# A change to a kernel

A Trainium2 kernel in Tile. Each change is traced through the code before it is run; then its result is given, and at the end why.

## The kernel

This version passes the check below. Lines that stand in the diff are not repeated here, as marked.

~~~python
from contextlib import ExitStack
import concourse.bass as bass
import concourse.tile as tile
from concourse import mybir
from concourse._compat import with_exitstack
from concourse.masks import make_identity
F32 = mybir.dt.float32
F16 = mybir.dt.float16
BF16 = mybir.dt.bfloat16
I32 = mybir.dt.int32
AF = mybir.ActivationFunctionType
ALU = mybir.AluOpType
AX = mybir.AxisListType
NEG_SLOPE = 0.2
EPS_DEN = 1e-16
EPS_LN = 1e-5
NO_EDGE = -1e30
@with_exitstack
def kernel_body(
    ctx: ExitStack,
    tc: tile.TileContext,
    x: bass.AP,
    src: bass.AP,
    dst: bass.AP,
    w1: bass.AP,
    a_src1: bass.AP,
    a_dst1: bass.AP,
    b1: bass.AP,
    w2: bass.AP,
    a_src2: bass.AP,
    a_dst2: bass.AP,
    b2: bass.AP,
    out: bass.AP,
):
    nc = tc.nc
    P = 128
    N, D = x.shape
    H = a_src1.shape[0]
    E = src.shape[0]
    NT = N // P
    DC = D // P
    HALF = D // 2
    EC = E // P
    EH = EC // 2
    HK = DC // 2
    HN = N // 2
    L, R = slice(0, HALF), slice(HALF, D)
    assert N == NT * P and NT == 4 and D == DC * P and E == EC * P and EC == 2 * EH and EH <= P
    assert N <= 512 and HALF <= 512 and DC == 2 * HK
    const = ctx.enter_context(tc.tile_pool(name="const", bufs=1))
    keep = ctx.enter_context(tc.tile_pool(name="keep", bufs=1))
# ... lines 52 to 64 stand in the diff
        t_ = hpool.tile([P, NT, D], F32, name="hs")
        for t in range(NT):
            nc.sync.dma_start(t_[:, t, :], x[t * P:(t + 1) * P, :])
        return t_
    W1, W2, A = {}, {}, {}
    def load_w(W, h, slot, m):
        W[h] = []
        for r in range(2):
            w = wpool.tile([P, HK, D], F32, name=f"{slot}{r}")
            for k in range(r * HK, (r + 1) * HK):
                nc.sync.dma_start(w[:, k - r * HK, :], m[k * P:(k + 1) * P, :])
            W[h].append(w)
        t1 = wpool.tile([P, HK, HALF], F32, name=f"{slot}t1")
        upper = m[:HK * P, :].rearrange("(k p) d -> p k d", p=P)
        nc.sync.dma_start(t1, upper[:, :, L])
        nc.gpsimd.dma_start(t1, upper[:, :, R], accum_op=ALU.add)
        W[h].append(t1)
        def rest():
            nc.gpsimd.dma_start(W[h][0][:, :, R], m[HK * P:, R].rearrange("(k p) d -> p k d", p=P),
                                accum_op=ALU.add)
        return rest
    def load_w1(h, slot="w1"):
        return load_w(W1, h, slot, w1[:, h * D:(h + 1) * D])
    def load_w2(h, slot="w2"):
        return load_w(W2, h, slot, w2[h * D:(h + 1) * D, :])
# ... lines 90 to 96 stand in the diff
    W1[0] = [wpool.tile([P, HK, D], F32, name=f"w1{r}") for r in range(2)]
    for tiles, cols in (((2,), L), ((3,), R), ((0, 1), None)):
        for t in tiles:
            nc.scalar.dma_start(x_sb[:, t, :], x[t * P:(t + 1) * P, :])
        if cols is not None:
# ... lines 102 to 115 stand in the diff
    make_identity(nc, ident)
    eps_ln = const.tile([P, 1], F32, name="eps_ln")
    nc.vector.memset(eps_ln, EPS_LN)
    ones = const.tile([P, 1], F32, name="ones")
    nc.vector.memset(ones, 1.0)
    picks = const.tile([P, 2], F32, name="picks")
    for j in range(2):
        nc.vector.tensor_reduce(picks[:, j:j + 1], ident.rearrange("p (j k) -> p k j", k=32)[:, j, :], axis=AX.X,
# ... lines 124 to 132 stand in the diff
            nc.tensor.transpose(psi[:, (2 * j + r) * EH:(2 * j + r + 1) * EH], idx_f[:, j, r, :],
                                ident[:EH, :EH])
    nc.vector.tensor_copy(idx, psi[:, :2 * EC].rearrange("p (j c) -> p j c", j=2))
# ... lines 136 to 142 stand in the diff
            runs.append([c, c])
# ... lines 144 to 152 stand in the diff
                                   accum_out=stray)
    pst = tr.tile([P, 512], F32, name="tr")
    nc.tensor.matmul(pst[:1, :1], stray, ones, start=True, stop=True)
    flag = const.tile([1, 1], I32, name="flag")
    nc.vector.tensor_copy(flag, pst[:1, :1])
    cnt = keep.tile([P, NT, N], F32, name="cnt")
    absent = keep.tile([P, NT, N], BF16, name="absent")
    xT = keep.tile([P, DC, N], F32, name="xT")
    xS = keep.tile([P, 3, HK, HN], F32, name="xS")
    scr = keep.tile([P, D], BF16, name="scr")
    V = keep.tile([P, DC, 2], F32, name="V")
    al2 = keep.tile([P, 2, NT], F32, name="al2")
    own2 = keep.tile([P, NT], F32, name="own2")
    def left(aT, s):
        a11, a12 = aT[:, :HK, :HN], aT[:, HK:, :HN]
        a21, a22 = aT[:, :HK, HN:], aT[:, HK:, HN:]
        tt = nc.vector.tensor_tensor
        return dict(P1=a11, P2=a12, P3=s[:, 2], P4=a22, P5=s[:, 0], P6=s[:, 1], P7=a21), [
            lambda: tt(s[:, 0], a21, a22, op=ALU.subtract),
            lambda: tt(s[:, 1], s[:, 0], a11, op=ALU.subtract),
            lambda: tt(a21, a11, a21, op=ALU.subtract),
            lambda: tt(s[:, 2], a12, s[:, 1], op=ALU.add),
        ]
    def right(W_, slot):
        lo, hi, t1 = W_
        b11, t3, b21, b22 = lo[:, :, L], lo[:, :, R], hi[:, :, L], hi[:, :, R]
        t2, t4 = (wpool.tile([P, HK, HALF], F32, name=f"{slot}t{j}") for j in (2, 4))
        tt = nc.vector.tensor_tensor
        return dict(P1=b11, P2=b21, P3=b22, P4=t4, P5=t1, P6=t2, P7=t3), [
            lambda: tt(t2, t1, b22, op=ALU.add),
            lambda: tt(t4, t2, b21, op=ALU.add),
        ]
    def product(ps, A_, B_, p, i, start):
        for k in range(HK):
            nc.tensor.matmul(ps[:, :HALF], A_[p][:, k, i * P:(i + 1) * P], B_[p][:, k, :],
                             start=start and k == 0, stop=k == HK - 1, skip_group_check=True)
# ... lines 189 to 194 stand in the diff
                                           op1=ALU.mult, accum_out=al[:, t:t + 1])
    def projection(h, XA, B_):
        HS[h] = hs = hpool.tile([P, NT, D], F32, name="hs")
        new_alpha(h)
        bank = {}
        tt = nc.vector.tensor_tensor
        def pair(p, i, start, empty):
            def multiply():
                if start:
                    bank[i] = mm.tile([P, 512], F32, name="mm")
                product(bank[i], XA, B_, p, i, start)
            return multiply, lambda: empty(i, bank[i][:, :HALF])
        steps = [
            ("P1", True, lambda i, ps: nc.scalar.copy(hs[:, 2 + i, L], ps)),
            ("P2", False, lambda i, ps: nc.scalar.copy(hs[:, i, L], ps)),
            ("P6", True, lambda i, ps: tt(hs[:, i, R], hs[:, 2 + i, L], ps, op=ALU.add)),
            ("P7", True, lambda i, ps: tt(hs[:, 2 + i, R], hs[:, i, R], ps, op=ALU.add)),
            ("P4", False, lambda i, ps: tt(hs[:, 2 + i, L], hs[:, i, R], ps, op=ALU.add)),
            ("P5", True, lambda i, ps: tt(hs[:, 2 + i, R], ps, hs[:, 2 + i, R], op=ALU.subtract)),
            ("P3", False, lambda i, ps: tt(hs[:, i, R], ps, hs[:, i, R], op=ALU.subtract)),
        ]
        return [pair(p, i, start, empty) for p, start, empty in steps for i in range(2)]
    def second(h, A_, B_):
        bank = {}
        def pair(p, i, start, acc, new):
            def multiply():
                if start:
                    bank[i] = mm.tile([P, 512], F32, name="mm")
                product(bank[i], A_, B_, p, i, start)
            def empty():
                a, ps = acc(i), bank[i][:, :HALF]
                if new and (h == 0 or h == H - 1 and p == "P1"):
                    nc.vector.tensor_scalar(a, ps, -1.0 if p == "P7" else 1.0, None, op0=ALU.mult)
                else:
                    nc.vector.tensor_tensor(a, a, ps, op=ALU.subtract if p == "P7" else ALU.add)
            return multiply, empty
        steps = [
            ("P1", True, lambda i: u2[:, i, :], True),
            ("P2", False, lambda i: h2[:, i, L], True),
            ("P6", True, lambda i: u2[:, i, :], False),
            ("P7", True, lambda i: h2[:, 2 + i, R], True),
            ("P4", False, lambda i: h2[:, 2 + i, L], True),
            ("P5", True, lambda i: h2[:, 2 + i, R], False),
# ... lines 238 to 243 stand in the diff
            for j, k in enumerate(ks):
                nc.tensor.transpose(ps[:, j * P:(j + 1) * P], x_sb[:, t, k * P:(k + 1) * P], ident)
            nc.scalar.copy(xT[:, ks.start:ks.stop, t * P:(t + 1) * P],
                           ps[:, :len(ks) * P].rearrange("p (k n) -> p k n", n=P))
    b1T = const.tile([P, H * DC], F32, name="b1T")
    nb1T = const.tile([P, H * DC], F32, name="nb1T")
    def counted(t, ps):
        nc.scalar.copy(cnt[:, t, :], ps[:, :N])
        nc.scalar.activation(absent[:, t, :], ps[:, :N], AF.Relu, bias=far, scale=NO_EDGE)
    def whole_projection(h):
        HS[h] = hs = hpool.tile([P, NT, D], F32, name="hs")
        new_alpha(h)
        bank = {}
        def step(t, cols, r):
            def multiply():
                if r == 0:
                    bank[t, cols.start] = mm.tile([P, 512], F32, name="mm")
                ps = bank[t, cols.start][:, :HALF]
                for k in range(HK):
                    nc.tensor.matmul(ps, xT[:, r * HK + k, t * P:(t + 1) * P], W1[h][r][:, k, cols],
                                     start=r == 0 and k == 0, stop=r == 1 and k == HK - 1)
                if r == 1:
                    nc.scalar.copy(hs[:, t, cols], ps)
# ... lines 267 to 273 stand in the diff
            nc.tensor.transpose(BC[h][:, t * P:(t + 1) * P],
                                AL[h][0][:, t:t + 1].to_broadcast([P, P]), ident)
    def lift(h, t):
        q = qpool.tile([P, N], F32, name="q")
# ... lines 278 to 380 stand in the diff
    def rank(q, t):
        nmax = small.tile([P, 1], F32, name="nmax")
        nc.vector.tensor_tensor_reduce(out=q, in0=q, in1=absent[:, t, :], scale=1.0, scalar=-NO_EDGE,
                                       op0=ALU.add, op1=ALU.min, accum_out=nmax)
        nc.scalar.activation(q, q, AF.Exp, bias=nmax, scale=-1.0)
        return q
    def weigh(q, t, scale=True):
        den = small.tile([P, 1], F32, name="den")
        nc.vector.scalar_tensor_tensor(q, q, 1.0, cnt[:, t, :], op0=ALU.mult, op1=ALU.mult,
                                       accum_out=den)
        rden = small.tile([P, 1], F32, name="rden")
        nc.vector.tensor_scalar(rden, den, EPS_DEN, None, op0=ALU.add)
        nc.vector.reciprocal(rden, rden)
        if scale:
            nc.vector.tensor_scalar(q, q, rden, None, op0=ALU.mult)
        return rden
    def turn(q, t):
        ps = tr.tile([P, 512], F32, name="tr")
# ... lines 399 to 416 stand in the diff
        pairs[n][0]()
        if n > 4:
            pairs[n - 1][1]()
# ... lines 420 to 459 stand in the diff
        spread(h + 1)
        pairs[2][0]()
        gsums[2]()
        pairs[3][0]()
        gsums[3]()
        pairs[2][1]()
        pairs[3][1]()
        q = []
        for n in range(2, 7):
            for m, _ in pairs[2 * n:2 * n + 2]:
                m()
            if n < 6:
                q.append(scores(h + 1, n - 2))
            if n > 2:
                weigh(q[n - 3], n - 3)
            for _, e in pairs[2 * n:2 * n + 2]:
                e()
        if h + 2 < H:
            load_w2(h + 1)()
        if h + 2 < H:
            B_, sums = right(W1[h + 2], "w1")
            pairs = projection(h + 2, XA, B_)
            B2, sums2 = right(W2[h + 1], "w2")
            for n in range(14):
# ... lines 484 to 493 stand in the diff
        else:
# ... lines 495 to 508 stand in the diff
        finish.append(aggregate(H - 1, c))
# ... lines 510 to 516 stand in the diff
            sums2.pop(0)()
    rows = tr.tile([P, 512], F32, name="tr")
    nc.vector.memset(rows, 0.0)
    def add_rows(lhsT, rhs, j, cols, start, stop):
        nc.tensor.matmul(rows[32 * j:32 * j + 2, cols], lhsT, rhs, start=start, stop=stop,
                         tile_position=(0, 32 * j), skip_group_check=True)
    every = slice(0, N)
    pairs = second(H - 1, GA, B2)
    pairs[0][0]()
    for c in range(4):
        add_rows(V[:, c, :], gT[:, c, :], c, every, True, c == 3)
    pairs[1][0]()
    pairs[0][1]()
    finish.pop(0)()
    for c in (4, 5):
# ... lines 532 to 538 stand in the diff
    pairs[1][1]()
    pairs[2][0]()
    BC[H] = bc.tile([P, 512], F32, name="bc")
    nc.tensor.matmul(BC[H][:, :N], picks[:, 0:1].to_broadcast([P, P]), row2, start=True, stop=True)
    own = tr.tile([P, 512], F32, name="tr")
    for t in range(NT):
        nc.tensor.matmul(own[:, t:t + 1], row2[:, t * P:(t + 1) * P], picks[:, 1:2], start=True, stop=True)
    gsums[2]()
    pairs[3][0]()
    gsums[3]()
    nc.vector.tensor_copy(own2, own[:, :NT])
    AL[H] = (None, own2)
    pairs[2][1]()
    pairs[3][1]()
    q, rden = [], []
    for n in range(2, 7):
        for m, _ in pairs[2 * n:2 * n + 2]:
# ... lines 556 to 571 stand in the diff
        for g, cols in enumerate((L, R)):
            ps = mm.tile([P, 512], F32, name="mm")
            for s in (2, 3, 0, 1):
                nc.tensor.matmul(ps[:, :HALF], PT[:, s, t * P:(t + 1) * P], h2[:, s, cols],
                                 start=(s == 2), stop=(s == 1))
            if t == g == 0:
                turn(q[3], 3)
# ... lines 579 to 584 stand in the diff
        nc.scalar.activation(rstd, mv[:, 1:2], AF.Sqrt, bias=eps_ln)
        nc.vector.reciprocal(rstd, rstd)
        nc.vector.tensor_scalar(y[:, t, :], y[:, t, :], mv[:, 0:1], rstd, op0=ALU.subtract, op1=ALU.mult)
        nc.sync.dma_start(out[t * P:(t + 1) * P, :], y[:, t, :])
_INS = ['x', 'src', 'dst', 'L0_gnn_W1', 'L0_gnn_a_src1', 'L0_gnn_a_dst1', 'L0_gnn_b1',
        'L0_gnn_W2', 'L0_gnn_a_src2', 'L0_gnn_a_dst2', 'L0_gnn_b2']
_OUTS = [((512, 768), 'float32')]
def kernel(**inputs):
    import numpy as _np
    import concourse.bacc as _bacc
    import concourse.tile as _tile
    from concourse import mybir as _mybir
    from concourse.bass_utils import run_bass_kernel_spmd as _run
    nc = _bacc.Bacc("TRN2", target_bir_lowering=False, num_devices=1)
    arrays, args = {}, []
    for name in _INS:
        a = _np.ascontiguousarray(inputs[name])
        arrays[f"in_{name}_dram"] = a
        args.append(nc.dram_tensor(f"in_{name}_dram", a.shape, _mybir.dt.from_np(a.dtype), kind="ExternalInput").ap())
    for i, (shape, dtype) in enumerate(_OUTS):
        dt = _mybir.dt.from_np(_np.dtype(dtype))
        args.append(nc.dram_tensor(f"out_{i}_dram", shape, dt, kind="ExternalOutput").ap())
    with _tile.TileContext(nc) as tc:
        kernel_body(tc, *args)
    r = _run(nc, [arrays], core_ids=[0])
    got = tuple(r.results[0][f"out_{i}_dram"] for i in range(len(_OUTS)))
    return got[0]
~~~

## The check

Each version is built for the chip and then run in the instruction-level simulator with its race detector on. The run must end, and the outputs must be finite and agree with the reference within bounds. A version can fail by a data race, a semaphore race, a deadlock, NaN or inf, wrong values, a read of memory that it has not written, or a refusal by the build. The simulator fills memory that was never written with NaN and refuses most reads of bytes that still belong to an earlier tile. Tile gives a tile its slot at its first write; tiles of one tag take their slots in the order in which the code first writes them, while other ready work may be reordered; a deadlock over slots is found when the kernel is built.

## Change 1, to the kernel above

~~~diff
--- before.py
+++ after.py
@@ -52,13 +52,16 @@
     wpool = ctx.enter_context(tc.tile_pool(name="weights", bufs=1))
     hpool = ctx.enter_context(tc.tile_pool(name="hpool", bufs=2))
     small = ctx.enter_context(tc.tile_pool(name="small", bufs=4))
+    qpool = ctx.enter_context(tc.tile_pool(name="qpool", bufs=4))
+    counting = ExitStack()
+    ohp = counting.enter_context(tc.tile_pool(name="onehot", bufs=1))
     mm = ctx.enter_context(tc.tile_pool(name="mm", bufs=5, space=bass.MemoryType.PSUM))
     tr = ctx.enter_context(tc.tile_pool(name="tr", bufs=2, space=bass.MemoryType.PSUM))
     bc = ctx.enter_context(tc.tile_pool(name="bc", bufs=1, space=bass.MemoryType.PSUM))
     ctx.enter_context(tc.manual_schedule())
     def row_bcast(ap_row):
         return bass.AP(tensor=ap_row.tensor, offset=ap_row.offset, ap=[[0, P], [1, D]])
-    idx_i = const.tile([EH, 2, 2, P], I32, name="idx_i")
+    idx_i = ohp.tile([EH, 2, 2, P], I32, name="idx_i")
     for j, v in enumerate((dst, src)):
         nc.sync.dma_start(idx_i[:, j], v.rearrange("(r c p) -> c r p", p=P, c=EH))
     def load_x():
@@ -90,7 +93,7 @@
     def load_a(h, a_s, a_d):
         A[h] = []
         for name, a in (("a_s", a_s), ("a_d", a_d)):
-            v = wpool.tile([P, D], F32, name=name, bufs=2)
+            v = wpool.tile([P, D], F32, name=name)
             nc.sync.dma_start(v, row_bcast(a))
             A[h].append(v)
     x_sb = hpool.tile([P, NT, D], F32, name="hs")
@@ -102,14 +105,10 @@
             for r in range(2):
                 nc.sync.dma_start(W1[0][r][:, :, cols],
                                   w1[r * HK * P:(r + 1) * HK * P, cols].rearrange("(k p) d -> p k d", p=P))
-    b1_rows = const.tile([H * DC, P], F32, name="b1_rows")
+    b1_rows = ohp.tile([H * DC, P], F32, name="b1_rows")
     nc.sync.dma_start(b1_rows, b1.rearrange("(j p) -> j p", p=P))
-    load_w1(1, "w2")()
     load_a(0, a_src1[0], a_dst1[0])
-    load_a(1, a_src1[1], a_dst1[1])
-    b2_bc = const.tile([P, D], F32, name="b2_bc")
-    nc.sync.dma_start(b2_bc, row_bcast(b2))
-    nodes = const.tile([P, N], F16, name="nodes")
+    nodes = ohp.tile([P, N], F16, name="nodes")
     nc.gpsimd.iota(nodes, pattern=[[1, N]], base=0, channel_multiplier=0,
                    allow_small_or_imprecise_dtypes=True)
     ident = const.tile([P, P], F32, name="ident")
@@ -124,9 +123,9 @@
                                 op=ALU.add)
     far = const.tile([P, 1], F32, name="far")
     nc.vector.memset(far, -NO_EDGE)
-    idx_f = const.tile([EH, 2, 2, P], F32, name="idx_f")
+    idx_f = ohp.tile([EH, 2, 2, P], F32, name="idx_f")
     nc.vector.tensor_copy(idx_f, idx_i)
-    idx = const.tile([P, 2, EC], F32, name="idx")
+    idx = ohp.tile([P, 2, EC], F32, name="idx")
     psi = tr.tile([P, 512], F32, name="tr")
     for j in range(2):
         for r in range(2):
@@ -136,7 +135,7 @@
     B = 32
     W = 2 * B
     first = [min(max(round(((c + 0.5) * P * N / E) / B - 1), 0), N // B - 2) for c in range(EC)]
-    base = const.tile([P, EC], F32, name="base")
+    base = ohp.tile([P, EC], F32, name="base")
     runs = []
     for c in range(EC):
         if not runs or first[c] != first[runs[-1][0]]:
@@ -144,9 +143,9 @@
         runs[-1][1] = c + 1
     for lo, hi in runs:
         nc.gpsimd.memset(base[:, lo:hi], float(first[lo] * B))
-    rel = const.tile([P, EC], F16, name="rel")
+    rel = ohp.tile([P, EC], F16, name="rel")
     nc.vector.tensor_tensor(rel, idx[:, 0, :], base, op=ALU.subtract)
-    below = const.tile([P, EC], F16, name="below")
+    below = ohp.tile([P, EC], F16, name="below")
     nc.vector.tensor_scalar(below, rel, 0.0, None, op0=ALU.is_lt)
     stray = const.tile([P, 1], F32, name="stray")
     nc.vector.scalar_tensor_tensor(below, rel, float(W), below, op0=ALU.is_ge, op1=ALU.add,
@@ -189,6 +188,10 @@
     HS, AL, BC = {}, {}, {}
     def new_alpha(h):
         AL[h] = (small.tile([P, NT], F32, name="al_s"), small.tile([P, NT], F32, name="al_d"))
+    def half_logits(h, t):
+        return [lambda al=al, a=a, sign=sign: nc.vector.scalar_tensor_tensor(
+            scr, HS[h][:, t, :], sign, a, op0=ALU.mult, op1=ALU.mult, accum_out=al[:, t:t + 1])
+            for al, a, sign in zip(AL[h], A[h], (1.0, -1.0))]
     def logits(h, feats, t):
         for al, a, sign in zip(AL[h], A[h], (1.0, -1.0)):
             nc.vector.scalar_tensor_tensor(scr, feats[:, t, :], sign, a, op0=ALU.mult,
@@ -238,6 +241,7 @@
             ("P3", False, lambda i: h2[:, i, R], True),
         ]
         return [pair(p, i, *rest) for p, *rest in steps for i in range(2)]
+    load_w1(1, "w2")()
     def turn_x(t):
         for ks in (range(4), range(4, DC)):
             ps = mm.tile([P, 512], F32, name="mm")
@@ -267,7 +271,6 @@
             return multiply
         groups = ((2, L), (3, L), (2, R), (3, R), (0, L), (0, R), (1, L), (1, R))
         return [step(t, cols, r) for t, cols in groups for r in range(2)]
-    qpool = ctx.enter_context(tc.tile_pool(name="qpool", bufs=4))
     def spread(h):
         BC[h] = bc.tile([P, 512], F32, name="bc")
         for t in range(NT):
@@ -278,103 +281,104 @@
         nc.scalar.activation(q, BC[h][:, :N], AF.Identity, bias=AL[h][1][:, t:t + 1], scale=-1.0)
         nc.vector.scalar_tensor_tensor(q, q, NEG_SLOPE, q, op0=ALU.mult, op1=ALU.min)
         return q
-    with tc.tile_pool(name="onehot", bufs=4) as ohp:
-        order = []
-        for g in range(NT):
-            rs = [list(range(lo, hi)) for lo, hi in runs if lo * NT // EC == g]
-            while any(rs):
-                order.append([r.pop(0) for r in rs if r])
-        hits = {}
-        for c in range(EC):
-            for k in range(2):
-                hits[first[c] + k] = hits.get(first[c] + k, 0) + 1
-        todo = dict(hits)
-        cps, done = {}, 0
-        od = ohp.tile([P, EC, W], BF16, name="odw", bufs=1)
-        def destinations(lo, hi):
-            hi = min(hi, EC)
-            nc.vector.tensor_tensor(od[:, lo:hi, :],
-                                    rel[:, lo:hi].unsqueeze(2).to_broadcast([P, hi - lo, W]),
-                                    nodes[:, :W].unsqueeze(1).to_broadcast([P, hi - lo, W]),
-                                    op=ALU.is_equal)
-        def sources(wave):
-            hot = {}
+    order = []
+    for g in range(NT):
+        rs = [list(range(lo, hi)) for lo, hi in runs if lo * NT // EC == g]
+        while any(rs):
+            order.append([r.pop(0) for r in rs if r])
+    hits = {}
+    for c in range(EC):
+        for k in range(2):
+            hits[first[c] + k] = hits.get(first[c] + k, 0) + 1
+    todo = dict(hits)
+    cps, done = {}, 0
+    od = ohp.tile([P, EC, W], BF16, name="odw", bufs=1)
+    def destinations(lo, hi):
+        hi = min(hi, EC)
+        nc.vector.tensor_tensor(od[:, lo:hi, :],
+                                rel[:, lo:hi].unsqueeze(2).to_broadcast([P, hi - lo, W]),
+                                nodes[:, :W].unsqueeze(1).to_broadcast([P, hi - lo, W]),
+                                op=ALU.is_equal)
+    def sources(wave):
+        hot = {}
+        for c in wave:
+            hot[c] = ohp.tile([P, N], BF16, name="os", bufs=28)
+            nc.vector.tensor_scalar(hot[c], nodes, idx[:, 1, c:c + 1], None, op0=ALU.is_equal)
+        return hot
+    def count(wave, hot):
+        nonlocal done
+        for k in range(2):
             for c in wave:
-                hot[c] = ohp.tile([P, N], BF16, name="os", bufs=28)
-                nc.vector.tensor_scalar(hot[c], nodes, idx[:, 1, c:c + 1], None, op0=ALU.is_equal)
-            return hot
-        def count(wave, hot):
-            nonlocal done
-            for k in range(2):
-                for c in wave:
-                    b = first[c] + k
-                    t, r = b * B // P, b * B % P
-                    if t not in cps:
-                        cps[t] = tr.tile([P, 512], F32, name="tr")
-                    nc.tensor.matmul(cps[t][r:r + B, :N], od[:, c, k * B:(k + 1) * B], hot[c],
-                                     start=todo[b] == hits[b], stop=todo[b] == 1,
-                                     tile_position=(0, r), skip_group_check=True)
-                    todo[b] -= 1
-            while done < NT and all(todo[b] == 0 for b in range(done * P // B, (done + 1) * P // B)):
-                counted(done, cps[done])
-                done += 1
-        XA, xsums = left(xT, xS)
-        B1, tsums = right(W1[1], "w2")
-        items = whole_projection(0)
-        turns = {0: 2, 2: 3, 6: 0, 10: 1}
-        wholes = len(items)
-        extra = {2: xsums[:1], 3: tsums[:1], 4: [*tsums[1:], lambda: logits(0, HS[0], 2)],
-                 5: [xsums[1], lambda: logits(0, HS[0], 3)], 6: [*xsums[2:], lambda: logits(0, HS[0], 0)],
-                 7: [lambda: logits(0, HS[0], 1)]}
-        BW = 4
-        batches = [order[i:i + BW] for i in range(0, len(order), BW)]
-        pos, ready, quarter = 0, 0, EC // NT
-        for n, batch in enumerate(batches):
-            while ready <= max(c for wave in batch for c in wave):
-                destinations(ready, ready + quarter)
-                ready += quarter
-            hot = [sources(wave) for wave in batch]
-            for f in extra.pop(n, []):
-                f()
-            want = min(2 + ((n + 1) * (wholes + 4) * BW + len(order) - 1) // len(order), wholes + 4)
-            while pos < want:
-                if pos == wholes:
-                    pairs = projection(1, XA, B1)
-                    items += [lambda p=p: (p[0](), p[1]()) for p in pairs[:4]]
-                if pos in turns:
-                    turn_x(turns[pos])
-                items[pos]()
-                pos += 1
-            if n == 2:
-                psb = mm.tile([P, 512], F32, name="mm")
-                nc.tensor.transpose(psb[:, :H * DC], b1_rows, ident[:H * DC, :H * DC])
-                nc.scalar.copy(b1T, psb[:, :H * DC])
-                nc.scalar.activation(nb1T, psb[:, :H * DC], AF.Copy, scale=-1.0)
-            if n + 1 == len(batches):
-                spread(0)
-                q = [lift(0, t) for t in range(NT)]
-            if n == 1:
-                again = nc.values_load(flag[:1, :1], min_val=0, max_val=E)
-            for wave, h_ in zip(batch, hot):
-                count(wave, h_)
-        assert not extra and pos == len(items) and done == NT
-        with tc.If(again != 0):
-            for t in range(NT):
-                ps = mm.tile([P, 512], F32, name="mm")
-                for c in range(EC):
-                    o1 = ohp.tile([P, P], BF16, name="od")
-                    o2 = ohp.tile([P, N], BF16, name="os", bufs=28)
-                    nc.vector.tensor_scalar(o1, nodes[:, t * P:(t + 1) * P], idx[:, 0, c:c + 1], None,
-                                            op0=ALU.is_equal)
-                    nc.vector.tensor_scalar(o2, nodes, idx[:, 1, c:c + 1], None, op0=ALU.is_equal)
-                    nc.tensor.matmul(ps[:, :N], o1, o2, start=c == 0, stop=c == EC - 1)
-                counted(t, ps)
+                b = first[c] + k
+                t, r = b * B // P, b * B % P
+                if t not in cps:
+                    cps[t] = tr.tile([P, 512], F32, name="tr")
+                nc.tensor.matmul(cps[t][r:r + B, :N], od[:, c, k * B:(k + 1) * B], hot[c],
+                                 start=todo[b] == hits[b], stop=todo[b] == 1,
+                                 tile_position=(0, r), skip_group_check=True)
+                todo[b] -= 1
+        while done < NT and all(todo[b] == 0 for b in range(done * P // B, (done + 1) * P // B)):
+            counted(done, cps[done])
+            done += 1
+    XA, xsums = left(xT, xS)
+    B1, tsums = right(W1[1], "w2")
+    items = whole_projection(0)
+    turns = {0: 2, 2: 3, 6: 0, 10: 1}
+    wholes = len(items)
+    extra = {2: xsums[:1], 4: [lambda: logits(0, HS[0], 2)],
+             5: [xsums[1], lambda: logits(0, HS[0], 3)], 6: [*xsums[2:], lambda: logits(0, HS[0], 0)],
+             7: [lambda: logits(0, HS[0], 1)], 8: tsums[:1], 9: tsums[1:]}
+    BW = 4
+    batches = [order[i:i + BW] for i in range(0, len(order), BW)]
+    pos, ready, quarter = 0, 0, EC // NT
+    for n, batch in enumerate(batches):
+        while ready <= max(c for wave in batch for c in wave):
+            destinations(ready, ready + quarter)
+            ready += quarter
+        hot = [sources(wave) for wave in batch]
+        for f in extra.pop(n, []):
+            f()
+        want = min(2 + ((n + 1) * (wholes + 4) * BW + len(order) - 1) // len(order), wholes + 4)
+        while pos < want:
+            if pos == wholes:
+                pairs = projection(1, XA, B1)
+                items += [lambda p=p: (p[0](), p[1]()) for p in pairs[:4]]
+            if pos in turns:
+                turn_x(turns[pos])
+            items[pos]()
+            pos += 1
+        if n == 2:
+            psb = mm.tile([P, 512], F32, name="mm")
+            nc.tensor.transpose(psb[:, :H * DC], b1_rows, ident[:H * DC, :H * DC])
+            nc.scalar.copy(b1T, psb[:, :H * DC])
+            nc.scalar.activation(nb1T, psb[:, :H * DC], AF.Copy, scale=-1.0)
+        if n + 1 == len(batches):
+            spread(0)
+            q = [lift(0, t) for t in range(NT)]
+        if n == 1:
+            again = nc.values_load(flag[:1, :1], min_val=0, max_val=E)
+        for wave, h_ in zip(batch, hot):
+            count(wave, h_)
+    assert not extra and pos == len(items) and done == NT
+    with tc.If(again != 0):
+        for t in range(NT):
+            ps = mm.tile([P, 512], F32, name="mm")
+            for c in range(EC):
+                o1 = ohp.tile([P, P], BF16, name="od", bufs=4)
+                o2 = ohp.tile([P, N], BF16, name="os", bufs=28)
+                nc.vector.tensor_scalar(o1, nodes[:, t * P:(t + 1) * P], idx[:, 0, c:c + 1], None,
+                                        op0=ALU.is_equal)
+                nc.vector.tensor_scalar(o2, nodes, idx[:, 1, c:c + 1], None, op0=ALU.is_equal)
+                nc.tensor.matmul(ps[:, :N], o1, o2, start=c == 0, stop=c == EC - 1)
+            counted(t, ps)
+    counting.close()
     late = ctx.enter_context(tc.tile_pool(name="late", bufs=1))
     h2 = late.tile([P, NT, D], F32, name="h2")
     u2 = late.tile([P, 2, HALF], F32, name="u2")
     gT = late.tile([P, DC, N], F32, name="gT")
     gS = late.tile([P, 3, HK, HN], F32, name="gS")
     PT = late.tile([P, NT, N], F32, name="PT")
+    pS = late.tile([P, 3, 2, HN], F32, name="pS")
     work = ctx.enter_context(tc.tile_pool(name="work", bufs=2))
     def scores(h, t):
         return rank(lift(h, t), t)
@@ -399,18 +403,86 @@
         for s in range(NT):
             nc.tensor.transpose(ps[:, s * P:(s + 1) * P], q[:, s * P:(s + 1) * P], ident)
         nc.scalar.copy(PT[:, :, t * P:(t + 1) * P], ps[:, :N].rearrange("p (s d) -> p s d", d=P))
+    def elu(h, c, z, cols, name, spare=None):
+        j = h * DC + c
+        n = z.shape[-1]
+        neg = work.tile([P, n], F32, name=f"n{name}")
+        pos = work.tile([P, n], F32, name=f"z{name}") if spare is None else spare
+        nc.scalar.activation(neg, z, AF.Relu, bias=nb1T[:, j:j + 1], scale=-1.0)
+        nc.scalar.activation(pos, z, AF.Relu, bias=b1T[:, j:j + 1])
+        nc.scalar.activation(neg, neg, AF.Exp, scale=-1.0)
+        return lambda: nc.vector.scalar_tensor_tensor(gT[:, c, cols], neg, -1.0, pos, op0=ALU.add, op1=ALU.add)
     def aggregate(h, c):
         ps = mm.tile([P, 512], F32, name="mm")
         for s in range(NT):
             nc.tensor.matmul(ps[:, :N], HS[h][:, s, c * P:(c + 1) * P], PT[:, s, :],
                              start=(s == 0), stop=(s == NT - 1))
-        j = h * DC + c
-        neg = work.tile([P, N], F32, name="neg")
-        pos = work.tile([P, N], F32, name="pos")
-        nc.scalar.activation(neg, ps[:, :N], AF.Relu, bias=nb1T[:, j:j + 1], scale=-1.0)
-        nc.scalar.activation(pos, ps[:, :N], AF.Relu, bias=b1T[:, j:j + 1])
-        nc.scalar.activation(neg, neg, AF.Exp, scale=-1.0)
-        return lambda: nc.vector.scalar_tensor_tensor(gT[:, c, :], neg, -1.0, pos, op0=ALU.add, op1=ALU.add)
+        return elu(h, c, ps[:, :N], slice(0, N), "r")
+    near, far_ = slice(0, HN), slice(HN, N)
+    def left_sums(h):
+        hs = HS[h]
+        a11, a12, a21, a22 = hs[:, :2, L], hs[:, 2:, L], hs[:, :2, R], hs[:, 2:, R]
+        s1, s2, s4 = (gS.rearrange("p a k n -> p a (k n)")[:, j, :].rearrange("p (k n) -> p k n", k=2)
+                      for j in range(3))
+        tt = nc.vector.tensor_tensor
+        return dict(P1=a11, P2=a12, P3=s4, P4=a22, P5=s1, P6=s2, P7=a21), [
+            lambda: tt(s1, a21, a22, op=ALU.subtract),
+            lambda: tt(s2, s1, a11, op=ALU.subtract),
+            lambda: tt(a21, a11, a21, op=ALU.subtract),
+            lambda: tt(s4, a12, s2, op=ALU.add),
+        ]
+    def right_sums():
+        b11, b12, b21, b22 = PT[:, :2, near], PT[:, :2, far_], PT[:, 2:, near], PT[:, 2:, far_]
+        t1, t2, t4 = pS[:, 0], pS[:, 1], pS[:, 2]
+        tt = nc.vector.tensor_tensor
+        return dict(P1=b11, P2=b21, P3=b22, P4=t4, P5=t1, P6=t2, P7=b12), [
+            lambda: tt(t1, b11, b12, op=ALU.add),
+            lambda: tt(t2, t1, b22, op=ALU.add),
+            lambda: tt(b12, b12, b22, op=ALU.add),
+            lambda: tt(t4, t2, b21, op=ALU.add),
+        ]
+    def mixed(h, A_, B_, fill):
+        tt = nc.vector.tensor_tensor
+        behind = []
+        def some(n):
+            for f in fill[:n]:
+                f()
+            del fill[:n]
+        for c in range(HK):
+            u = work.tile([P, HN], F32, name="u")
+            w = work.tile([P, HN], F32, name="w")
+            zr = work.tile([P, N], F32, name="zr")
+            bank = {}
+            def part(p, over=None):
+                if over is None:
+                    bank[p] = mm.tile([P, 512], F32, name="mm")
+                else:
+                    bank[p] = bank[over]
+                for k in range(2):
+                    nc.tensor.matmul(bank[p][:, :HN], A_[p][:, k, c * P:(c + 1) * P], B_[p][:, k, :],
+                                     start=over is None and k == 0, stop=k == 1, skip_group_check=True)
+                return bank[p][:, :HN]
+            nc.scalar.copy(u, part("P1"))
+            if behind:
+                behind = behind[0]()
+            tt(u, u, part("P6"), op=ALU.add)
+            tt(w, u, part("P7"), op=ALU.add)
+            for f in behind[:1]:
+                f()
+            near_l = elu(h, c, part("P2", over="P1"), near, "l")
+            some(1)
+            tt(zr[:, far_], part("P5"), w, op=ALU.subtract)
+            for f in behind[1:]:
+                f()
+            tt(zr[:, near], u, part("P4", over="P7"), op=ALU.add)
+            near_l()
+            tt(u, part("P3", over="P5"), u, op=ALU.subtract)
+            some(1)
+            def others(c=c, u=u, zr=zr):
+                return [elu(h, HK + c, zr, slice(0, N), "r", spare=zr), elu(h, c, u, far_, "l", spare=u)]
+            behind = [others]
+        return behind[0]()
+    load_a(1, a_src1[1], a_dst1[1])
     for t in range(NT):
         rank(q[t], t)
     for n in range(4, 14):
@@ -420,40 +492,61 @@
         if n in (5, 7, 8, 9):
             t = (5, 7, 8, 9).index(n)
             weigh(q[t], t)
+        if n == 7:
+            AA, sums = left_sums(0)
+            for f in sums[:2]:
+                f()
         if 8 <= n < 12:
             turn(q[n - 8], n - 8)
+        if n == 10:
+            for f in sums[2:]:
+                f()
+        if n == 11:
+            logits(1, HS[1], 2)
         if n > 11:
-            logits(1, HS[1], n - 10)
+            if n == 12:
+                BB, sums = right_sums()
+            sums.pop(0)()
+            sums.pop(0)()
+    logits(1, HS[1], 3)
     pairs[13][1]()
     load_w2(0)()
     B2, pending = right(W2[0], "w2")
     for h in range(H - 1):
         if h + 2 < H:
             load_w1(h + 2)()
-            load_a(h + 2, a_src1[h + 2], a_dst1[h + 2])
         else:
             last_sum = load_w2(H - 1, "w1")
-            load_a(H, a_src2[0], a_dst2[0])
+            A[H] = []
+            for j, a in ((2, a_src2[0]), (4, a_dst2[0])):
+                v = wpool.tile([P, HK, HALF], F32, name=f"w1t{j}").rearrange("p k n -> p (k n)")[:, :D]
+                nc.sync.dma_start(v, row_bcast(a))
+                A[H].append(v)
         GA, gsums = left(gT, gS)
-        finish = []
-        for c in range(DC):
-            finish.append(aggregate(h, c))
-            if c:
-                finish.pop(0)()
-            if c in (0, 2 if h + 2 < H else 1):
-                logits(h + 1, HS[h + 1], c // 2 if h + 2 < H else c)
-            if h + 2 == H and c > 1:
-                for k in ((0, 1), (2,), (3,), (4, 5))[c - 2]:
-                    for v, a, sign in zip(range(2), A[H], (1.0, -1.0)):
-                        nc.vector.scalar_tensor_tensor(scr, W2[H - 1][k // HK][:, k % HK, :], sign, a, op0=ALU.mult,
-                                                       op1=ALU.mult, accum_out=V[:, k, v:v + 1])
-            if c > 1 and pending:
-                pending.pop(0)()
+        if h + 2 < H:
+            finish = mixed(h, AA, BB, pending + [p for t in range(2) for p in half_logits(h + 1, t)])
+        else:
+            finish = []
+            for c in range(DC):
+                finish.append(aggregate(h, c))
+                if c:
+                    finish.pop(0)()
+                if c < 2:
+                    logits(h + 1, HS[h + 1], c)
+                else:
+                    for k in ((0, 1), (2,), (3,), (4, 5))[c - 2]:
+                        for v, a, sign in zip(range(2), A[H], (1.0, -1.0)):
+                            nc.vector.scalar_tensor_tensor(scr, W2[H - 1][k // HK][:, k % HK, :], sign, a,
+                                                           op0=ALU.mult, op1=ALU.mult, accum_out=V[:, k, v:v + 1])
+        pending = []
+        if h + 2 < H:
+            load_a(h + 2, a_src1[h + 2], a_dst1[h + 2])
         pairs = second(h, GA, B2)
         for m, _ in pairs[:2]:
             m()
         pairs[0][1]()
-        finish.pop(0)()
+        for f in finish:
+            f()
         gsums[0]()
         gsums[1]()
         pairs[1][1]()
@@ -484,10 +577,16 @@
                 pairs[n][0]()
                 if n < 2:
                     sums[n]()
+                if n == 1:
+                    AA, sums3 = left_sums(h + 1) if h + 3 < H else (None, [])
                 pairs[n][1]()
-                if n in (1, 3, 5, 7):
-                    turn(q[n // 2], n // 2)
-                if n in (8, 10):
+                if n < 4:
+                    turn(q[n], n)
+                if n == 5 and h + 3 < H:
+                    BB, sums3 = right_sums()
+                if 1 <= n < 9 and h + 3 < H:
+                    sums3.pop(0)()
+                if n in (9, 10):
                     sums2.pop(0)()
                 if n in (11, 13):
                     logits(h + 2, HS[h + 2], 2 + (n - 11) // 2)
@@ -495,14 +594,16 @@
             for t in range(NT):
                 turn(q[t], t)
             last_sum()
-            B2, sums2 = right(W2[H - 1], "w1")
+            B2, sums2 = right(W2[H - 1], "w2")
     xr = load_x()
+    b2_bc = wpool.tile([P, HK, D], F32, name="w20")[:, 0, :]
+    nc.sync.dma_start(b2_bc, row_bcast(b2))
     AL[H] = (al2[:, 0, :], al2[:, 1, :])
     GA, gsums = left(gT, gS)
     finish = []
     parts = [(h2[:, 2 + i, L], i, ALU.add) for i in range(2)] + [
         (h2[:, j + i, R], i, ALU.subtract) for j in (2, 0) for i in range(2)]
-    def fold():
+    def fold(parts):
         for part, i, op in parts:
             nc.vector.tensor_tensor(part, part, u2[:, i, :], op=op)
     for c in range(DC):
@@ -510,7 +611,7 @@
         if c:
             finish.pop(0)()
         if c == 0:
-            fold()
+            fold(parts)
         elif c < 5:
             logits(H, h2, c - 1)
         if c in (2, 4):
@@ -532,7 +633,7 @@
         add_rows(V[:, c, :], gT[:, c, :], c - 4, every, False, True)
     for t in range(NT):
         add_rows(al2[:, :, t], ident, 2, slice(t * P, (t + 1) * P), False, t == NT - 1)
-    row2 = work.tile([P, N], F32, name="neg")
+    row2 = work.tile([P, N], F32, name="nr")
     nc.scalar.copy(row2, rows[:, :N])
     gsums[0]()
     gsums[1]()
@@ -556,16 +657,20 @@
             m()
         if n < 6:
             q.append(scores(H, n - 2))
+        empty = [e for _, e in pairs[2 * n:2 * n + 2]]
+        empty[0]()
         if n > 2:
             rden.append(weigh(q[n - 3], n - 3, scale=False))
-        for _, e in pairs[2 * n:2 * n + 2]:
-            e()
-        if n == 2:
-            fold()
+        empty[1]()
+        if n == 3:
+            fold(parts[:2])
+        elif n == 4:
+            fold(parts[2:])
         if n > 3:
             turn(q[n - 4], n - 4)
-    for t in range(NT):
-        nc.gpsimd.tensor_tensor(xr[:, t, :], xr[:, t, :], b2_bc, op=ALU.add)
+    def bias(t):
+        nc.vector.tensor_tensor(xr[:, t, :], xr[:, t, :], b2_bc, op=ALU.add)
+    bias(0)
     y = hpool.tile([P, NT, D], F32, name="hs")
     for t in range(NT):
         st = small.tile([P, 2, nc.vector.BN_STATS_DIM], F32, name="st")
@@ -579,6 +684,8 @@
             nc.vector.scalar_tensor_tensor(y[:, t, cols], ps[:, :HALF], rden[t], xr[:, t, cols],
                                            op0=ALU.mult, op1=ALU.add)
             nc.vector.bn_stats(st[:, g, :], y[:, t, cols])
+            if g == 0 and t + 1 < NT:
+                bias(t + 1)
         mv = small.tile([P, nc.vector.BN_AGGR_DIM], F32, name="mv")
         nc.vector.bn_aggr(mv, st)
         rstd = small.tile([P, 1], F32, name="rstd")
~~~

### Trace

1. Hunks in order.
 - Pools: `qpool` moves up. `ohp` opens before the PSUM pools under `counting`. `idx_i`, `b1_rows`, `nodes`, `idx_f`, `idx`, `base`, `rel`, `below` move from `const` to `ohp`.
 - `load_a`: `a_s`/`a_d` go from two slots to one. The early `load_a(1)` and `b2_bc` go; `load_w1(1, "w2")` moves down.
 - `half_logits` is new. The counting block is dedented, with `tsums` at keys 8 and 9.
 - `late` gains `pS`. `elu`, `left_sums`, `right_sums` and `mixed` are new, with work tags `u`, `w`, `zr`, `nr`, `nl`, `zl`.
 - Layer-1 loop: sums, fills, A[H] in `w1t2`/`w1t4`, last B2 sums in `w2t2`/`w2t4`.
 - Tail: `b2_bc` in `w20`, `row2` under `nr`, split `fold`, `bias` on the Vector engine.

2. Sizes. N=512 by NT==4; the output gives D=768, so DC=6, HK=3, HALF=384, HN=256. `H` and E are not printed.

3. Pool lifetime. `counting.close()` ends `ohp` after the `If`, while `mm`, `tr`, `bc` stay open. Those are PSUM; in SBUF `ohp` is the last opened, so nothing in SBUF lies above it. Is any moved tile read after the close? `nodes`, `idx`, `rel`, `below`, `b1_rows` are last read in the batches or the `If`; `stray`, `flag`, `b1T`, `nb1T` stay in `const`. Later code uses `ident`, `picks`, `far`. Closed. "od" now carries `bufs=4` explicitly, matching its former pool default.

4. Space, per partition in the late phase.
 - keep: 8192+4096+12288+9216+1536+128=35456.
 - weights: 4×9216+6×4608+2×3072=70656. hpool 24576. qpool 8192.
 - small about 1152, const about 1200.
 - late: 12288+3072+12288+9216+8192+6144=51200.
 - work: (1024+1024+2048+2048+1024+1024)×2=16384.
 
 The sum is about 208816. The Trainium skill's SBUF page gives about 208 KiB = 212992 usable, so about 4 KiB remains. The growth of 14336 is offset by 6144 from `a_s`/`a_d` and more than 8 KiB from `const`, so the total does not exceed the old one. It fits.

5. Batch keys. `assert not extra` needs batches 0 to 9. The old code needed at least 8. With EC=128, `first` steps every 8 chunks, with 12 at each end: 12+8+8+12=40 waves, so 10 batches, and key 9 is served exactly. With EC=96 there would be about 8 batches and the assert would fire. E is not printed, so this is a residual risk. The `tsums` results `t2`, `t4` are first read by P6 and P4, which are pairs 4 and later; only pairs 0 to 3 run in the batches. The order holds.

6. One slot for `a_s`. `load_a(1)` is written after keys 4 to 7 have issued all `logits(0, ..)`. Its readers, `logits(1, .., 2)` at n=11, `logits(1, .., 3)` and the fills, follow it. In the loop `load_a(h + 2)` follows `mixed`. Are all fills drained by then? h=0 has 2 pending plus 4 half logits = 6; `some(1)` runs twice for each of 3 chunks = 6. Later h has 4. Drained, so `spread(h + 1)` finds all of AL[h+1].

7. Rows of HS[1]. Row 2's right half is emptied by `pairs[10][1]()`, called at n=11 just before `logits(1, HS[1], 2)`. Row 3 is emptied at n=12, before the logits after the loop. Complete.

8. Algebra of `mixed`. With s1=a21−a22, s2=s1−a11, s3=a11−a21, s4=a12+s2 and t1=b11+b12, t2=t1+b22, t3=b12+b22, t4=t2+b21, negating A's second block column, B's second block row and B's first block column turns this into the Winograd form. It yields C11=p1+p2, C22=p5−(p1+p6+p7), C21=p1+p6+p7+p4, C12=p5+p3−(p1+p6). The code computes `zr[far]`=P5−w, `zr[near]`=u+(P7+P4), u=(P5+P3)−u, and near_l from P1+P2. All four agree. Features L with near columns go to chunk c, and `zr` to chunk HK+c.

9. In-place sums. `a21` of HS[0] is overwritten at n=10, after all logits of head 0 and after s1 was formed at n=7. `b12` of PT is overwritten third, after t1 read it; turns 0 to 3 end at n=11 and `right_sums` starts at n=12. In the loop, turns fill n=0..3, left sums pop at n=1..4, right sums at 5..8: eight pops for eight entries. HS[h+1] is overwritten after its logits. `gS` is scratch here: `gsums` of second(h) overwrite it after `mixed` has issued its matmuls, and left_sums(h+1) starts after second(h) is emitted. Tracked hazards order both.

10. PSUM in `mixed`. Each chunk takes four banks of five, one each for P1, P6, P7 and P5. P2, P4, P3 write without start onto P1, P7, P5. The PSUM page says such a matmul adds where has_written is set and that engine reads do not clear the bits; each tile has its own bank, so no other start clears them. Each reuse follows a last read issued earlier: chunk 0's P1 bank by `near_l`'s activations, its P5 bank by `tt(u, part("P3"...))`. No slot cycle. Each Vector operation takes one PSUM input, as that page allows.

11. Work tags. Is `zr` in `elu` a clash with `zr` in `mixed`? `elu(.., "r", spare=zr)` allocates no second one; only `aggregate` does, in other iterations. Chunk 2's `zr` needs chunk 0's released; its last reader is `behind[:1]` in chunk 1, issued earlier. `nl`: chunk 1 holds one from `others` and one from `near_l`, two slots, and both are consumed before chunk 2 asks. `u` of chunk 0 is last read by `behind[1:]` in chunk 1, before chunk 2's copy. In `elu` with a spare, `neg` reads z before `pos` overwrites it, on one engine and tracked. No cycle.

12. `finish` after `mixed`. `pairs[0]` and `pairs[1]` read a11, chunks 0 to 2 near, written by `near_l()` already. The last two writes follow, then `gsums` read them. In the aggregate branch one closure remains and is called.

13. Borrowed weight slots. A[H] in `w1t2`/`w1t4` replaces the sums of projection(H−1), finished at h=H−3. They must live until `logits(H, ..)`; the new `right(W2[H - 1], "w2")` avoids those tags. `w20` last held W2[H−2], read by second(H−2), already emitted; W2[H−1] sits in `w1`. V is formed before `last_sum()` alters W2[H−1]. With H=2 `pending` would be dropped unrun; `mixed` would then never run, and the loads for h+2 point to H of 3 or more.

14. Tail. u2 is final after n=2; the fold at n=3 and n=4 only adds or subtracts into h2, which commutes with P7, P4, P5, P3. `bias(t+1)` precedes the use of `xr[:, t+1]`, and `bias(0)` precedes t=0. `row2` under `nr` comes after all `elu` readers are issued.

15. Weighing. No fault is certain. The riskiest new access is P2/P4/P3 accumulating over banks already read, closed by `bank[p] = bank[over]` with one start per bank and five slots. Residual doubt lies in the batch count and the 4 KiB space margin. A pass is forecast.

Verdict before the run: it passes the check (chance of passing: 83 in 100).

### Result

The version passed the check. It also gave the right result on a Trainium2 chip.

## Why change 1 passed

A near version deadlocked:

~~~text
DeadlockException: Deadlock detected!
Tile a_s_3844 (needed by I-3845, InstDMACopy from kernel.py::97) is waiting for a slot of tag 'a_s' (without tag= or offset=, a tile's tag is its name) of pool 'weights' (bufs=1); all of that tag's slots are held by a_s_3570.
Tile u_3781 (needed by I-3782, InstTensorCopy from kernel.py::454) is waiting for a slot of tag 'u' (without tag= or offset=, a tile's tag is its name) of pool 'work' (bufs=2); all of that tag's slots are held by u_3722, u_3739.
If the tiles on a line above must be live at the same time, raise bufs= for their tag or give some of them another tag.
  line 705, in kernel: with _tile.TileContext(nc) as tc:
~~~

From that version to this one (the hunks that bear on the fault; 6 others are left out):

~~~diff
--- before.py
+++ after.py
@@ -438,46 +442,45 @@
             lambda: tt(t4, t2, b21, op=ALU.add),
         ]
-    def mixed(h, A_, B_, between):
+    def mixed(h, A_, B_, fill):
         tt = nc.vector.tensor_tensor
-        bank, u, w, zr = {}, {}, {}, {}
-        finish = []
-        def part(c, j, p, start):
-            ps = bank[c][j // 2][:, j % 2 * HN:(j % 2 + 1) * HN]
-            for k in range(2):
-                nc.tensor.matmul(ps, A_[p][:, k, c * P:(c + 1) * P], B_[p][:, k, :], start=start and k == 0,
-                                 stop=k == 1, skip_group_check=True)
-            return ps
-        def first(c):
-            bank[c] = [mm.tile([P, 512], F32, name="mm") for _ in range(2)]
-            p1 = part(c, 0, "P1", True)
-            u[c] = work.tile([P, HN], F32, name="u")
-            nc.scalar.copy(u[c], p1)
-            p6, p7, p5 = part(c, 1, "P6", True), part(c, 2, "P7", True), part(c, 3, "P5", True)
-            w[c] = work.tile([P, HN], F32, name="w")
-            zr[c] = work.tile([P, N], F32, name="zr", bufs=3)
-            tt(u[c], u[c], p6, op=ALU.add)
-            tt(w[c], u[c], p7, op=ALU.add)
-            tt(zr[c][:, far_], p5, w[c], op=ALU.subtract)
-        def then(c):
-            p2, p4, p3 = part(c, 0, "P2", False), part(c, 2, "P4", False), part(c, 3, "P3", False)
-            now = [elu(h, c, p2, near, "l")]
-            tt(zr[c][:, near], w[c], p4, op=ALU.add)
-            tt(u[c], p3, u[c], op=ALU.subtract)
-            now.append(elu(h, HK + c, zr[c], slice(0, N), "r", spare=zr[c]))
-            now.append(elu(h, c, u[c], far_, "l", spare=u[c]))
-            return now
-        first(0)
-        first(1)
-        between[0]()
-        finish = then(0)
-        first(2)
-        for f in finish:
-            f()
-        between[1]()
-        finish = then(1)
-        last_ = then(2)
-        for f in finish:
-            f()
-        return last_
+        behind = []
+        def some(n):
+            for f in fill[:n]:
+                f()
+            del fill[:n]
+        for c in range(HK):
+            u = work.tile([P, HN], F32, name="u")
+            w = work.tile([P, HN], F32, name="w")
+            zr = work.tile([P, N], F32, name="zr")
+            bank = {}
+            def part(p, over=None):
+                if over is None:
+                    bank[p] = mm.tile([P, 512], F32, name="mm")
+                else:
+                    bank[p] = bank[over]
+                for k in range(2):
+                    nc.tensor.matmul(bank[p][:, :HN], A_[p][:, k, c * P:(c + 1) * P], B_[p][:, k, :],
+                                     start=over is None and k == 0, stop=k == 1, skip_group_check=True)
+                return bank[p][:, :HN]
+            nc.scalar.copy(u, part("P1"))
+            if behind:
+                behind = behind[0]()
+            tt(u, u, part("P6"), op=ALU.add)
+            tt(w, u, part("P7"), op=ALU.add)
+            for f in behind[:1]:
+                f()
+            near_l = elu(h, c, part("P2", over="P1"), near, "l")
+            some(1)
+            tt(zr[:, far_], part("P5"), w, op=ALU.subtract)
+            for f in behind[1:]:
+                f()
+            tt(zr[:, near], u, part("P4", over="P7"), op=ALU.add)
+            near_l()
+            tt(u, part("P3", over="P5"), u, op=ALU.subtract)
+            some(1)
+            def others(c=c, u=u, zr=zr):
+                return [elu(h, HK + c, zr, slice(0, N), "r", spare=zr), elu(h, c, u, far_, "l", spare=u)]
+            behind = [others]
+        return behind[0]()
     load_a(1, a_src1[1], a_dst1[1])
     for t in range(NT):
@@ -518,15 +524,20 @@
                 A[H].append(v)
         GA, gsums = left(gT, gS)
-        def rows(t):
-            logits(h + 1, HS[h + 1], t)
-            for f in pending:
-                f()
-            pending.clear()
-            if h + 2 == H:
-                for k in range(t * HK, (t + 1) * HK):
-                    for v, a, sign in zip(range(2), A[H], (1.0, -1.0)):
-                        nc.vector.scalar_tensor_tensor(scr, W2[H - 1][k // HK][:, k % HK, :], sign, a, op0=ALU.mult,
-                                                       op1=ALU.mult, accum_out=V[:, k, v:v + 1])
-        finish = mixed(h, AA, BB, [lambda: rows(0), lambda: rows(1)])
+        if h + 2 < H:
+            finish = mixed(h, AA, BB, pending + [p for t in range(2) for p in half_logits(h + 1, t)])
+        else:
+            finish = []
+            for c in range(DC):
+                finish.append(aggregate(h, c))
+                if c:
+                    finish.pop(0)()
+                if c < 2:
+                    logits(h + 1, HS[h + 1], c)
+                else:
+                    for k in ((0, 1), (2,), (3,), (4, 5))[c - 2]:
+                        for v, a, sign in zip(range(2), A[H], (1.0, -1.0)):
+                            nc.vector.scalar_tensor_tensor(scr, W2[H - 1][k // HK][:, k % HK, :], sign, a,
+                                                           op0=ALU.mult, op1=ALU.mult, accum_out=V[:, k, v:v + 1])
+        pending = []
         if h + 2 < H:
             load_a(h + 2, a_src1[h + 2], a_dst1[h + 2])
~~~

The place most easily broken is the two-slot `u` tag in `mixed`. In each chunk, `u` is also the `spare` of a deferred `elu`, so its last reader is a Vector closure.

In the near version `first(2)` stood before `for f in finish:`, the loop that runs the closures of `then(0)`. The message shows it: `u_3781`, needed by an `InstTensorCopy`, waits while `u_3722` and `u_3739` hold both slots. The hunk begins at line 438, so the message's `kernel.py::454` is `nc.scalar.copy(u[c], p1)`; only `first(2)` asks for a third `u` while two are held, so these are chunks 2, 0 and 1. It needs chunk 0's slot, whose last reader is one of those closures. They are written behind `tt(u[c], u[c], p6, op=ALU.add)` of chunk 2 on Vector, which needs that copy. That is a cycle. The near `zr` had `bufs=3`; `u` did not.

The `a_s` line is likely downstream: the logits of `rows(1)` stand behind the same closures, so the old `a_s` is never released.

In the passing version, chunk 1 runs `for f in behind[1:]:` before chunk 2's `nc.scalar.copy(u, part("P1"))`. Chunk 0's `u` is therefore fully read before a third is requested. The deciding rule is the message's: a first write waits until one of `bufs` slots is released. Under `tc.manual_schedule()` the code's order decides whether it can be.

The trace in hindsight. Step 11 decided it: "`u` of chunk 0 is last read by `behind[1:]` in chunk 1, before chunk 2's copy" is exactly the order the near version lacked. Step 15 ranked the PSUM reuse of step 10 as riskier; the near run shows the `u` slots were the closer danger. Step 3 is wrong on two names, without effect on its conclusion: `below` is last read before the batches, and `far` is read only in `counted`, before the close. Recounts agree: about 208,700 bytes against about 208 KiB, 40 waves in 10 batches for EC=128, six fills for six `some(1)` calls, and the negated Winograd signs. Step 5 guessed E and step 13 guessed H. Step 4 summed the late phase, not the counting phase. The pass settles the space and batch-count doubts for these inputs only.

To carry over. When a software-pipelined loop defers the last read of a tile into a closure, check that the closure is issued before the first write that needs that tile's slot again, for every tag the closure holds, including a buffer passed as `spare`.
